# A change to a kernel

A Trainium2 kernel in Tile. Each change is traced through the code before it is run; then its result is given, and at the end why.

## The inputs

The reference program's inputs, by name, type and shape:

~~~text
x: float32 [8, 512, 256]
ctx_1024: float32 [8, 512, 256]
mask_1x1xSxS2_ik0: int32 [1, 1, 512, 512]
g_xattn: float32 [1]
g_ffn: float32 [1]
L0_xattn_wq: float32 [256, 256]
L0_xattn_bq: float32 [256]
L0_xattn_wk: float32 [256, 256]
L0_xattn_bk: float32 [256]
L0_xattn_wv: float32 [256, 256]
L0_xattn_bv: float32 [256]
L0_xattn_wo: float32 [256, 256]
L0_xattn_bo: float32 [256]
L0_ffn_router_w: float32 [256, 8]
L0_ffn_router_b: float32 [8]
L0_ffn_expert_up: float32 [8, 1024, 256]
L0_ffn_expert_down: float32 [8, 256, 1024]
~~~

## The kernel

This version passes the check below. Parts that the changes do not touch are left out, as marked.

~~~python
from collections import deque
from contextlib import ExitStack
import concourse.bass as bass
import concourse.tile as tile
from concourse import mybir
from concourse.ap import dram_disjoint_views
from concourse.masks import make_identity
from concourse._compat import with_exitstack
F32 = mybir.dt.float32
I32 = mybir.dt.int32
U32 = mybir.dt.uint32
BF16 = mybir.dt.bfloat16
AF = mybir.ActivationFunctionType
ALU = mybir.AluOpType
AX = mybir.AxisListType
PSUM = bass.MemoryType.PSUM
P = 128
B, S, D = 8, 512, 256
H, DH = 16, 16
E, FF = 8, 1024
DC = D // P
QT = S // P
FC = FF // P
EPS = 1e-5
NEG = -1e9
WINDOW = P
RSQRT_MAGIC = 1597463007.0
TOKENS = B * S
GROUP = 2 * P
PAIRS = 2 * TOKENS // GROUP
SINGLES = E
TABLE = TOKENS // GROUP
PARTS = (3, 6, B, B)
ENDS = [-(-(b * S * 2 - E * (GROUP - 1)) // GROUP) for b in PARTS[:2]] + [PAIRS]
SIZES = [ENDS[0], ENDS[1] - ENDS[0], ENDS[2] - ENDS[1], SINGLES]
OFTEN = SINGLES // 2
TABLES = E * TABLE + SIZES[2]
ENTRY = 16
FIELDS = 3
JOBS = [(k, n) for k in range(2) for n in range(SIZES[k])]
# ... lines 41 to 44 left out
MAIN = len(JOBS)
JOBS += [(3, n) for n in range(OFTEN, SINGLES)]
@with_exitstack
def flamingo_layer(ctx: ExitStack, tc: tile.TileContext, a: dict, out: bass.AP):
    nc = tc.nc
    const = ctx.enter_context(tc.tile_pool(name="const", bufs=1))
    keep = ctx.enter_context(tc.tile_pool(name="keep", bufs=1))
    def fixed(shape, name, dtype=F32):
        return const.tile(shape, dtype, tag=name, name=name)
    xs = {}
# ... lines 55 to 58 left out
    def token_rows(ap, b):
        return ap[b * S : (b + 1) * S, :].rearrange("(t p) d -> p t d", p=P)
    def load_x(b, pool=keep, queue=nc.sync):
        xs[b] = pool.tile([P, QT, D], F32, tag="x", name=f"x{b}", bufs=5 if b else 1)
        queue.dma_start(out=xs[b], in_=token_rows(a["x"], b))
    w = {}
    for n in ("wqT", "woT"):
        w[n] = fixed([P, DC, D], n)
    early = ExitStack()
    mk = early.enter_context(tc.tile_pool(name="mask", bufs=1))
    def load_mask(pool):
        t = pool.tile([P, QT, S], I32, tag="mask_i", name="mask_i")
        for i in range(QT):
            nc.sync.dma_start(out=t[:, i, :], in_=a["mask"][i * P : (i + 1) * P, :])
        return t
    mask_i = load_mask(mk)
    load_x(0, queue=nc.scalar)
# ... lines 76 to 83 left out
    tg = fixed([P, 2], "tg")
    def load_w(n):
        nc.sync.dma_start(out=w[n], in_=a[n].rearrange("(c p) d -> p c d", p=P))
    keys_i = mk.tile([P, S], I32, tag="keys_i", name="keys_i")
# ... lines 88 to 95 left out
    ones = fixed([P, P], "ones")
# ... lines 97 to 102 left out
    before = fixed([P, P], "before")
# ... lines 104 to 112 left out
    def clear_table(t):
        many = t.rearrange("p (n c) -> p n c", c=ENTRY)[:, : TABLES * GROUP // P // 11]
        nc.gpsimd.memset(many, 0)
        nc.gpsimd.memset(many[:, :, 0], TOKENS)
        nc.gpsimd.memset(many[:, :, 1], TOKENS - 1)
        n = many.shape[1]
        nc.sync.dma_start(
            out=table.rearrange("(p r n) c -> p r (n c)", p=P, n=n),
            in_=t[:, : n * ENTRY].unsqueeze(1).to_broadcast([P, TABLES * GROUP // P // n, n * ENTRY]),
        )
# ... lines 123 to 128 left out
    full_i = mk.tile([P, 2 * TABLE], I32, tag="full_i", name="full_i")
# ... lines 130 to 132 left out
    slot_i = mk.tile([P, max(SIZES)], I32, tag="slot_i", name="slot_i")
    nc.gpsimd.iota(slot_i, pattern=[[1, max(SIZES)]], base=0, channel_multiplier=0)
    slot = fixed([P, max(SIZES)], "slot")
    nc.gpsimd.tensor_copy(slot, slot_i)
    ones_b = mk.tile([P, P], BF16, tag="ones_b", name="ones_b")
# ... lines 138 to 141 left out
    filled = keep.tile([P, E], F32, tag="filled", name="filled")
    nc.vector.tensor_scalar(filled, iota, float(TOKENS), None, ALU.mult)
    half = fixed([P, 2], "half")
    ident_v = ident.rearrange("p (g r i) -> p g r i", r=2, i=DH)
    for r in range(2):
        tc.keep_in_program_order(nc.vector.tensor_reduce(half[:, r : r + 1], ident_v[:, :, r, :], AX.XY, ALU.add))
    tops = [fixed([P, QT, 2 * (P + DH)], f"tops{c}") for c in range(DC)]
    for t in tops:
        nc.gpsimd.memset(t, 0.0)
    def measure(small, jobs, pin=False):
        nm = "_".join(f"{which}{b}" for b, which in jobs)
        n = len(jobs) * QT
        said = {}
        def column(name, i=0):
            return small.tile([P, 2 * QT], F32, tag=name, name=f"{name}_{nm}_{i}", bufs=3)[:, :n]
        def look(k):
            if "mv" not in said:
                said["mv"] = small.tile([P, 2 * QT, 2], F32, tag="mv", name=f"mv_{nm}", bufs=2)
            for t in range(QT):
                st = small.tile([P, 6], F32, tag="st", name=f"st_{nm}_{k}_{t}", bufs=4)
                ins = nc.vector.bn_stats(st, xs[jobs[k][0]][:, t, :])
                if t == 0 and pin:
                    tc.keep_in_program_order(ins)
                nc.vector.bn_aggr(said["mv"][:, k * QT + t, :], st)
        def settle(pin=False):
            mv = said["mv"]
            v = column("var")
            ins = nc.vector.tensor_scalar(v, mv[:, :n, 1], EPS, None, ALU.add)
            if pin:
                tc.keep_in_program_order(ins)
            y = column("rstd")
            nc.vector.tensor_scalar(y.bitcast(I32), v.bitcast(I32), -0.5, RSQRT_MAGIC, ALU.mult, ALU.add)
            for i in range(3):
                yy = column("yy", i)
                nc.vector.tensor_tensor(yy, y, y, ALU.mult)
                hv = column("hv", i)
                nc.vector.scalar_tensor_tensor(hv, yy, -0.5, v, ALU.mult, ALU.mult)
                y2 = column("rstd", i + 1) if i < 2 else column("rstd_end")
                nc.vector.scalar_tensor_tensor(y2, hv, 1.5, y, ALU.add, ALU.mult)
                y = y2
            shift = column("shift")
            nc.vector.scalar_tensor_tensor(shift, mv[:, :n, 0], -1.0, y, ALU.mult, ALU.mult)
            said["rstd"], said["shift"] = y, shift
        return said, [lambda k=k: look(k) for k in range(len(jobs))], settle
    def shared(p2, small, bank):
        def layernorms(jobs, pin=False, measured=None):
            said, looks, settle = measured or measure(small, [job[:2] for job in jobs], pin)
            def own(k):
                b, which, dst = jobs[k]
                def scale(ts):
                    if ts[0] == 0:
                        said[k] = p2.tile([P, QT, D], F32, tag="xn", name=f"xn_{which}_{b}")
                    for t in ts:
                        at = k * QT + t
                        ins = nc.scalar.activation(
                            said[k][:, t, :], xs[b][:, t, :], AF.Identity,
                            bias=said["shift"][:, at : at + 1], scale=said["rstd"][:, at : at + 1],
                        )
                        if t == ts[0] and pin:
                            tc.keep_in_program_order(ins)
                def turn(c):
                    ps = bank(f"xnT_ps_{which}_{b}_{c}")
                    for t in range(QT):
                        nc.tensor.transpose(ps[:, t * P : (t + 1) * P], said[k][:, t, c * P : (c + 1) * P], ident)
                    nc.scalar.copy((dst() if callable(dst) else dst)[:, c, :], ps)
                return (
                    lambda: said[k], [lambda ts=ts: scale(ts) for ts in ((0, 1), (2, 3))],
                    [lambda c=c: turn(c) for c in range(DC)],
                )
            return looks, settle, [own(k) for k in range(len(jobs))]
        def over_e(ap):
            return ap.unsqueeze(2).to_broadcast([P, QT, E])
        def over_t(ap):
            return ap.unsqueeze(1).to_broadcast([P, QT, E])
        def finish(b):
            x2T = p2.tile([P, DC, S], F32, tag="xnT", name=f"x2T{b}", bufs=1)
            said = {}
            def t3(name, dtype=F32):
                return small.tile([P, QT, E], dtype, tag=name, name=f"{name}{b}", bufs=2)
            def t2(name):
                return small.tile([P, QT], F32, tag=name, name=f"{name}{b}", bufs=2)
            def keep_rows(xn):
                nc.sync.dma_start(out=token_rows(rows, b), in_=xn)
            def keep_x():
                nc.sync.dma_start(out=token_rows(out, b), in_=xs[b])
            def logits():
                ps = bank(f"route_ps{b}")[:, :P]
                for dc in range(DC):
                    for t in range(QT):
                        nc.tensor.matmul(
                            ps[32 * t : 32 * t + 32, :], lhsT=rw[:, dc, :], rhs=x2T[:, dc, t * P : (t + 1) * P],
                            start=(dc == 0), stop=(dc == DC - 1),
                        )
                said["lgT"] = small.tile([P, P], F32, tag="lgT", name=f"lgT{b}", bufs=1)
                nc.scalar.copy(said["lgT"], ps)
            def route():
                ps = bank(f"lg_ps{b}")[:, :P]
                nc.tensor.transpose(ps, said["lgT"], ident)
# ... lines 240 to 260 left out
                picks = small.tile([P, QT, 2, E], F32, tag="picks", name=f"picks{b}", bufs=2)
# ... lines 262 to 268 left out
            def place():
# ... lines 270 to 274 left out
                counts = small.tile([P, 2, QT, E], F32, tag="counts", name=f"counts{b}", bufs=2)
# ... lines 276 to 281 left out
                at = small.tile([P, QT, 2], F32, tag="at", name=f"at{b}", bufs=2)
# ... lines 283 to 299 left out
            def enter(t):
                for i in range(2):
                    nc.gpsimd.indirect_dma_start(
                        out=table_parts[2 * t + i][:, :],
                        out_offset=bass.IndirectOffsetOnAxis(ap=place_i[:, t, i : i + 1], axis=0),
                        in_=entries[:, b % 2, t % QT, i, :], in_offset=None,
                    )
            places = [place] + [lambda t=t: enter(t) for t in range(b * QT, (b + 1) * QT)]
            return x2T, keep_x, keep_rows, logits, route, places
        return layernorms, finish
    load_w("wqT")
    wkv = fixed([P, DC, 2 * D], "wkv")
    for i, n in enumerate(("wkT", "wvT")):
        nc.sync.dma_start(out=wkv[:, :, i * D : (i + 1) * D], in_=a[n].rearrange("(c p) d -> p c d", p=P))
        w[n] = wkv[:, :, i * D : (i + 1) * D]
    load_w("woT")
    own = fixed([P, 1], "own")
    tc.keep_in_program_order(nc.vector.tensor_copy(own, own_i))
    keys = mk.tile([P, S], F32, tag="keys", name="keys")
    tc.keep_in_program_order(nc.vector.tensor_copy(keys, keys_i))
    ahead = mk.tile([P, 2, S], F32, tag="ahead", name="ahead")
    tc.keep_in_program_order(nc.vector.tensor_scalar(ahead[:, 0, :], keys, -1.0, float(S), ALU.mult, ALU.add))
# ... lines 322 to 329 left out
    act = mk.tile([P, S], F32, tag="act", name="act")
    first = fixed([P, 1], "first")
    window = fixed([P, 1], "window")
    window_i = fixed([P, 1], "window_i", I32)
    near_i = fixed([P, 1], "near_i", I32)
    with early, tc.tile_pool(name="ps_mask", bufs=1, space=PSUM) as ps_mask:
        def column(name, n=1):
            return mk.tile([P, n], F32, tag=name, name=name)
        def bank_0(name):
            return ps_mask.tile([P, 512], F32, tag="g", name=name, bufs=5)
        dropped = mk.tile([P, QT, S], BF16, tag="dropped", name="dropped")
        def compare(t):
            ins = nc.vector.tensor_scalar(dropped[:, t, :], mask_i[:, t, :], 0.0, None, ALU.is_equal)
            tc.keep_in_program_order(ins)
        norms_0 = measure(const, [(0, "a")], True)
        compare(0)
        compare(1)
        norms_0[1][0]()
        compare(2)
        compare(3)
        n_ps = ps_mask.tile([P, S], F32, tag="n", name="n_ps")
        for t in range(QT):
            nc.tensor.matmul(n_ps, lhsT=ones_b, rhs=dropped[:, t, :], start=(t == 0), stop=(t == QT - 1))
        nc.vector.tensor_scalar(act, n_ps, float(S), None, ALU.is_lt)
        junk = column("junk", S)
        uneven, end = column("uneven"), column("end")
        def most(src, dst):
            return nc.vector.tensor_tensor_reduce(
                junk, src, act, scale=1.0, scalar=0.0, op0=ALU.mult, op1=ALU.max, accum_out=dst
            )
        most(ahead[:, 0, :], first)
# ... lines 361 to 363 left out
        at = nc.values_load(
            window_i[0:1, 0:1], engines=(mybir.EngineType.SP,), min_val=0, max_val=S - WINDOW,
            skip_runtime_bounds_check_because="it is the lesser of the first key and S - WINDOW",
        )
        def load_window(pool, b):
            t = pool.tile([P, DC, WINDOW], F32, tag="win", name=f"win{b}", bufs=3 if b else 1)
            nc.sync.dma_start(
                out=t, in_=a["ctxT"][b].rearrange("(c p) s -> p c s", p=P)[:, :, bass.ds(at, WINDOW)]
            )
            return t
        win = load_window(mk, 0)
        for dst, src in (
            (gates[:, 0:1], a["g_xattn"].partition_broadcast(P)),
# ... lines 377 to 382 left out
        ):
            tc.keep_in_program_order(nc.sync.dma_start(out=dst, in_=src))
        norms_0[2](True)
        kept = fixed([P, 1], "kept")
        here = fixed([P, 1], "here")
        tc.keep_in_program_order(nc.vector.tensor_scalar(here, own, window, None, ALU.add))
        eq = column("eq", S)
        nc.vector.tensor_scalar(eq, keys, here, None, ALU.is_equal)
        nc.vector.tensor_tensor_reduce(eq, eq, act, scale=1.0, scalar=0.0, op0=ALU.mult, op1=ALU.max, accum_out=kept)
        diag = column("diag", P)
        nc.vector.tensor_scalar(diag, ident, kept, None, ALU.mult)
        row_ps = ps_mask.tile([P, P], F32, tag="row", name="row_ps")
        nc.tensor.matmul(row_ps, lhsT=ones, rhs=diag, start=True, stop=True)
        lead = fixed([P, 1], "lead")
        nc.vector.tensor_tensor(lead, here, first, ALU.is_equal)
        drop = column("drop", P)
        nc.vector.tensor_scalar(drop, row_ps, -1.0, 1.0, ALU.mult, ALU.add)
        pick = fixed([P, P], "pick")
        nc.vector.scalar_tensor_tensor(pick, drop, lead, diag, ALU.mult, ALU.add)
        bks = fixed([P, 2, DC], "bks")
        for i in range(2):
            ins = nc.vector.tensor_scalar(bks[:, i, :], bk, half[:, 1 - i : 2 - i], None, ALU.mult)
            tc.keep_in_program_order(ins)
        bqs = fixed([P, DC], "bqs")
        tc.keep_in_program_order(nc.vector.tensor_scalar(bqs, bq, 1.0 / DH**0.5, None, ALU.mult))
        def keep_ones(t):
            tc.keep_in_program_order(nc.vector.tensor_scalar(t[:, :, DH:], t[:, :, DH:], kept, None, ALU.mult))
        keep_ones(vals[0])
        tc.keep_in_program_order(most(ahead[:, 1, :], end))
        most(n_ps, uneven)
        near = column("near")
        nc.vector.tensor_tensor(near, end, first, ALU.subtract)
        nc.vector.tensor_scalar(near, near, float(WINDOW), None, ALU.is_le)
        nc.vector.scalar_tensor_tensor(near, end, 1.0, near, ALU.is_ge, ALU.mult)
        nc.vector.scalar_tensor_tensor(near, uneven, 0.0, near, ALU.is_le, ALU.mult)
        tc.keep_in_program_order(nc.vector.tensor_copy(near_i, near))
        for t in vals[1:]:
            keep_ones(t)
        def project(b, pool, bank, xnT, win):
            q, k, km, v = made_of(b)
            said = {}
            def keys_values():
                ps = bank(f"kv_ps{b}")
                for dc in range(DC):
                    nc.tensor.matmul(
                        ps, lhsT=win[:, dc, :], rhs=wkv[:, dc, :], start=(dc == 0), stop=(dc == DC - 1)
                    )
                said["kn"] = pool.tile([P, D], F32, tag="kn", name=f"kn{b}", bufs=1)
                nc.scalar.copy(said["kn"], ps[:, :D])
                nc.scalar.activation(
                    v[:, :, :DH], ps[:, D:].rearrange("p (h d) -> p h d", d=DH), AF.Identity, scale=kept
                )
            def keys_T():
                ps = bank(f"k_ps{b}")
                for c in range(DC):
                    nc.tensor.matmul(
                        ps[:, c * WINDOW : (c + 1) * WINDOW], lhsT=said["kn"][:, c * P : (c + 1) * P], rhs=pick,
                        start=True, stop=True,
                    )
                for i in range(2):
                    for c in range(DC):
                        nc.scalar.activation(
                            k[:, c, i, :], ps[:, c * WINDOW : (c + 1) * WINDOW], AF.Identity,
                            bias=bks[:, i, c : c + 1], scale=half[:, 1 - i : 2 - i],
                        )
            def keys_less():
                for i in range(2):
                    ins = nc.scalar.activation(km[:, :, i, :], k[:, :, i, :], AF.Identity, bias=less[:, i : i + 1])
                    tc.keep_in_program_order(ins)
            def queries(c):
                ps = bank(f"q_ps{b}_{c}")
                for dc in range(DC):
                    nc.tensor.matmul(
                        ps, lhsT=w["wqT"][:, dc, c * P : (c + 1) * P], rhs=xnT[:, dc, :],
                        start=(dc == 0), stop=(dc == DC - 1),
                    )
                nc.scalar.activation(q[:, c, :], ps, AF.Identity, bias=bqs[:, c : c + 1], scale=1.0 / DH**0.5)
            return keys_values, keys_T, keys_less, [lambda c=c: queries(c) for c in range(DC)]
        def made_of(b):
            return qs[b % 2], ks[b % 2], kms[b % 2], vals[b % 3]
        xnT_0 = mk.tile([P, DC, S], F32, tag="xnT", name="n_xnT0")
        _, scales, turns = shared(mk, const, bank_0)[0]([(0, "a", xnT_0)], True, norms_0)[2][0]
        keys_values, keys_T, keys_less, queries = project(0, mk, bank_0, xnT_0, win)
        for step in (*scales, keys_values, *turns, keys_T, *queries, keys_less):
            step()
        tc.keep_in_program_order(nc.scalar.activation(tg, gates, AF.Tanh))
    def experts(pool, seen, half_bank, bank, row_bank):
        plans = pool("plan", 1)
# ... lines 471 to 474 left out
        def halves(s):
            return 1 if JOBS[s][0] == 3 else 2
        def plan(k):
# ... lines 478 to 481 left out
            def planned(shape, name, dtype=F32):
                return plans.tile(shape, dtype, tag=f"{name}{k}", name=f"{name}{k}")
            def scratch(shape, name):
                return plans.tile(shape, F32, tag=name, name=f"{name}{k}")
# ... lines 486 to 537 left out
        def planned_for(s):
            k, n = JOBS[s]
            return (*tables[k], n)
        def number(row, n, most):
            return nc.values_load(
                row[0:1, n : n + 1], engines=(mybir.EngineType.SP,), min_val=0, max_val=most,
                skip_runtime_bounds_check_because="it counts the experts or the lines that begin before a group",
            )
        def list_rows(s):
            _, line_i, listed, n = planned_for(s)
            w = halves(s)
            lines = E * 2 * TABLE // w + SIZES[JOBS[s][0]]
            line = number(line_i, n, lines - 1)
            nc.sync.dma_start(
                out=listed[:, n],
                in_=table[: lines * w * P].rearrange("(r h p) c -> p r h c", h=w, p=P)[
                    :, bass.ds(line, 1), :, :FIELDS
                ].rearrange("p o h c -> p (o h) c"),
            )
        def load(s):
            whose_i, _, _, n = planned_for(s)
            e = number(whose_i, n, E - 1)
            up = weights.tile([P, DC, FF], F32, tag="up", name=f"up{s}")
            down = weights.tile([P, FC, D], F32, tag="down", name=f"down{s}")
            nc.sync.dma_start(out=up, in_=a["upT"][bass.ds(e, 1)].rearrange("o (c p) f -> p (o c) f", p=P))
            nc.sync.dma_start(out=down, in_=a["downT"][bass.ds(e, 1)].rearrange("o (c p) d -> p (o c) d", p=P))
            loaded[s] = (up, down)
        def rows_of(src, s, h, dst):
            _, _, listed, n = planned_for(s)
            nc.gpsimd.indirect_dma_start(
                out=dst, out_offset=None, in_=src[: seen[JOBS[s][0]], :],
                in_offset=bass.IndirectOffsetOnAxis(ap=listed[:, n, h, 1:2], axis=0),
            )
        def fetch(s):
            xg = gather.tile([P, 2, D], F32, tag="xg", name=f"xg{s}")
            for h in range(halves(s)):
                rows_of(rows, s, h, xg[:, h, :])
            fetched[s] = xg
        def turn(s):
            xg, w = fetched.pop(s), halves(s)
            ps = row_bank(f"x_ps{s}").rearrange("p (c r) -> p c r", c=DC)
            for dc in range(DC):
                for h in range(w):
                    nc.tensor.transpose(ps[:, dc, h * P : (h + 1) * P], xg[:, h, dc * P : (dc + 1) * P], ident)
            xT = gather.tile([P, DC, GROUP], F32, tag="xT", name=f"xT{s}", bufs=2)
            nc.vector.tensor_copy(xT[:, :, : w * P], ps[:, :, : w * P])
            turned[s] = xT
        def go_up(s, f):
            up, xT, n = loaded[s][0], turned[s], halves(s) * P
            if f == 0:
                made[s] = hpool.tile([P, FC, GROUP], F32, tag="hT", name=f"hT{s}")
            ps = half_bank(f"h_ps{s}_{f}").rearrange("p (i r) -> p i r", i=2)
            for i in range(2):
                for dc in range(DC):
                    nc.tensor.matmul(
                        ps[:, i, :n], lhsT=up[:, dc, (f + i) * P : (f + i + 1) * P], rhs=xT[:, dc, :n],
                        start=(dc == 0), stop=(dc == DC - 1),
                    )
            nc.scalar.activation(made[s][:, f : f + 2, :n], ps[:, :, :n], AF.Gelu)
        def fetch_y(s):
            ys[s] = gather.tile([P, 2, D], F32, tag="y", name=f"y{s}", bufs=2)
            for h in range(halves(s)):
                rows_of(out, s, h, ys[s][:, h, :])
# ... lines 601 to 616 left out
        def ups(s):
            return [lambda f=f: go_up(s, f) for f in range(0, FC, 2)]
        def downs(s):
            return [lambda h=h: go_down(s, h) for h in range(halves(s))]
        def compute(s, end, first):
            steps = [lambda: fetch(s + 2)] if s + 2 < end else []
            if s > first:
# ... lines 624 to 652 left out
    def attend_near(att):
        pool = lambda name, bufs, **kw: att.enter_context(tc.tile_pool(name=name, bufs=bufs, **kw))
# ... lines 655 to 657 left out
        def bank(name):
            return ps_g.tile([P, 512], F32, tag="g", name=name)
        plans, list_rows, fetch, load, turn_rows, ups, fetch_y, downs, compute, compute_extra = experts(
            pool, [b * S for b in PARTS], lambda name: ps_s.tile([P, 512], F32, tag="s", name=name), bank,
            lambda name: ps_o.tile([P, 512], F32, tag="av", name=name),
        )
        p2 = pool("near2", 2)
        small = pool("near_small", 4)
        layernorms, finish = shared(p2, small, bank)
        wins = {}
        def load_win(b):
            wins[b] = load_window(p2, b)
        load_win(1)
        load_x(1, p2)
        def scale_out():
            bias_ps = bank("bias_ps")[:, :D]
            for c in range(DC):
                rows_c = p2.tile([P, P], F32, tag="bv_rows", name=f"bv_rows{c}", bufs=1)
                nc.vector.tensor_scalar(rows_c, ones, bvT[:, c : c + 1], None, ALU.mult)
                nc.tensor.matmul(bias_ps, lhsT=rows_c, rhs=w["woT"][:, c, :], start=(c == 0), stop=(c == DC - 1))
            nc.vector.tensor_tensor(bo, bias_ps, bo, ALU.add)
            nc.vector.tensor_scalar(bo, bo, tg[:, 0:1], None, ALU.mult)
            nc.vector.tensor_scalar(w["woT"], w["woT"], tg[:, 0:1], None, ALU.mult)
        def add_bias(b):
            nc.gpsimd.tensor_tensor(xs[b], xs[b], bo.unsqueeze(1).to_broadcast([P, QT, D]), ALU.add)
        def prepare(b):
            xnT[b] = p2.tile([P, DC, S], F32, tag="xnT", name=f"n_xnT{b}", bufs=1)
            keys_values, keys_T, keys_less, queries = project(b, p2, bank, xnT[b], wins[b])
            return keys_values, keys_T, keys_less, lambda: add_bias(b), queries
        def find_tops(b, c, tp):
            q, k = made_of(b)[:2]
            top = tops[c]
            ps = [ps_s.tile([P, 2, 2, WINDOW], F32, tag="s", name=f"t_ps{b}_{c}_{tp}_{j}") for j in range(4)]
# ... lines 691 to 704 left out
        def lower_tops(b, c, i):
            q = made_of(b)[0]
            if i == 0:
                lowered[b, c] = p2.tile([P, 2, S], F32, tag="ql", name=f"ql{b}_{c}")
            ps = bank(f"top_ps{b}_{c}_{i}")
            for t in range(QT):
                nc.tensor.transpose(ps[:, t * P : (t + 1) * P], tops[c][:, t, P * i : P * i + P], ident)
            nc.vector.scalar_tensor_tensor(
                lowered[b, c][:, i, :], q[:, c, :], half[:, 1 - i : 2 - i], ps, ALU.mult, ALU.add
            )
        def weights_T(b, c, i):
            km = made_of(b)[2]
            pT = p2.tile([P, 4, S], F32, tag="pT", name=f"n_pT{b}_{c}_{i}")
            ps = [ps_s.tile([P, S], F32, tag="s", name=f"w_ps{b}_{c}_{i}_{j}") for j in range(4)]
# ... lines 719 to 728 left out
        def weigh(b, c, i, pT):
            if i == 0:
                outs[b, c] = p2.tile([P, S // 32, 2, DH], F32, tag="o", name=f"n_o{b}_{c}", bufs=1)
            o, r = outs[b, c], 1 - i
            av = ps_o.tile([P, S], F32, tag="av", name=f"n_av{b}_{c}_{i}")
# ... lines 734 to 739 left out
            raw = p2.tile([P, S // 32, 2, DH], F32, tag="raw", name=f"raw{b}_{c}_{i}", bufs=1)
            nc.vector.transpose(raw.rearrange("p k i d -> p (k i d)"), av)
            inv = small.tile([P, S // 32], F32, tag="inv", name=f"inv{b}_{c}_{i}", bufs=2)
# ... lines 743 to 746 left out
            if i == 1:
                oT = p2.tile([P, S], F32, tag="oT", name=f"oT{b}_{c}")
                nc.vector.transpose(oT, o.rearrange("p k i d -> p (k i d)"))
                outs[b, c] = oT
        def project_out(b, ts):
            ps = bank(f"proj_ps_{b}_{ts[0]}").rearrange("p (t d) -> p t d", d=D)
            for t in ts:
                for c in range(DC):
                    nc.tensor.matmul(
                        ps[:, t - ts[0], :], lhsT=outs[b, c][:, t * P : (t + 1) * P], rhs=w["woT"][:, c, :],
                        start=(c == 0), stop=(c == DC - 1),
                    )
            mine = xs[b][:, ts[0] : ts[0] + len(ts), :]
            nc.vector.tensor_tensor(mine, ps, mine, ALU.add)
        normal = {}
        def normalize(*jobs):
            looks, settle, each = layernorms(jobs, True)
            for job, own in zip(jobs, each):
                normal[job[:2]] = own
            return looks, settle
        def between(old, new, next_):
            plan = {(g, n): [] for g in range(4) for n in range(3)}
            def put(g, n, *steps):
                plan[g, n] += steps
            jobs = []
# ... lines 772 to 779 left out
            if new is not None:
                keys_values, keys_T, keys_less, bias, queries = prepare(new)
                _, scales, turns = normal[new, "a"]
                put(0, 2 if new == 1 else 0, keys_values)
                put(0, 1, *scales)
                put(1, 1, *turns, keys_T)
                put(3, 0, keys_less)
                put(2, 0, queries[0])
                put(2, 1, queries[1])
                if new == 2:
                    put(0, 2, scale_out)
                    put(1, 0, lambda: add_bias(0))
                    put(1, 2, lambda: add_bias(1))
                if new > 1:
                    put(2, 0, bias)
            if next_ is not None:
                put(0, 2, looks[-1])
            if old is not None:
                rows_f, scales, turns = normal[old, "f"]
                put(0, 1, lambda: project_out(old, (0, 1)))
                put(1, 0, lambda: project_out(old, (2, 3)), keep_x)
                put(1, 1, looks[0])
            if jobs:
                put(1, 2, settle)
            if old is not None:
                put(2, 0, *scales)
                put(2, 2, lambda: keep_rows(rows_f()))
                put(3, 0, *turns)
                put(3, 1, logits)
                put(3, 2, route)
# ... lines 810 to 813 left out
        def begin():
            for s in range(2):
                list_rows(s)
            for s in range(2):
                fetch(s)
                load(s)
            for s in range(2, SIZES[0]):
                list_rows(s)
# ... lines 822 to 837 left out
        DONE = 4
        xnT, later = {}, deque()
        looks, settle = normalize((1, "a", lambda: xnT[1]))
        for step in (*looks, settle):
            step()
        behind = None
        for b in range(-1, B):
            if b + 3 < B:
                load_x(b + 3, p2)
            if b + 3 < B:
                load_win(b + 3)
            if b == -1:
                clear_table(p2.tile([P, S], I32, tag="raw", name="none", bufs=1))
# ... lines 851 to 887 left out
        (place, enter, _), (last, enter_last, counts) = later
        mixed = [step for pair in zip(rest, [place, *enter] + [wait] * len(rest)) for step in pair]
        spread = [step for one in enter_last for step in (one, wait, wait)]
        queue = deque([*mixed, wait, last, *spread, *counts])
        for s in range(DONE, MAIN):
# ... lines 893 to 897 left out
    def attend_anywhere(att):
        pool = lambda name, bufs, **kw: att.enter_context(tc.tile_pool(name=name, bufs=bufs, **kw))
        p2 = pool("att2", 2)
        p4 = pool("att4", 3)
        small = pool("small", 4)
# ... lines 903 to 906 left out
        def bank(name):
            return ps_g.tile([P, 512], F32, tag="g", name=name)
        layernorms, finish = shared(p2, small, bank)
        ctxs = {}
        def divide(b, c, r, av, o):
            said = {}
            def fetch():
                said["raw"] = p2.tile([P, S], F32, tag="raw", name=f"raw_{b}_{c}_{r}")
                nc.scalar.copy(said["raw"], av)
            def turn():
                ps = bank(f"o_ps_{b}_{c}_{r}")
                for t in range(QT):
                    nc.tensor.transpose(ps[:, t * P : (t + 1) * P], said["raw"][:, t * P : (t + 1) * P], ident)
                parts = ps.rearrange("p (t j i) -> p t j i", t=QT, i=2 * DH)
                rinv = small.tile([P, QT, 4], F32, tag="rinv", name=f"rinv_{b}_{c}_{r}")
                nc.vector.reciprocal(rinv, parts[:, :, :, DH])
                nc.vector.tensor_tensor(
                    o[c].rearrange("p t (j r) d -> p t j r d", r=2)[:, :, :, r, :], parts[:, :, :, :DH], rinv.unsqueeze(3).to_broadcast([P, QT, 4, DH]), ALU.mult,
                )
            return [fetch, turn]
        def project_out(b, t, o):
            said = {}
            def turn():
                ps = bank(f"oT_ps_{b}_{t}")
                for c in range(DC):
                    nc.tensor.transpose(ps[:, c * P : (c + 1) * P], o[c][:, t].rearrange("p h d -> p (h d)"), ident)
                oT = p2.tile([P, DC, P], F32, tag="oT", name=f"oT_{b}_{t}")
                nc.scalar.copy(oT.rearrange("p c q -> p (c q)"), ps[:, :D])
                said["oT"] = oT
            def add():
                ps = bank(f"proj_ps_{b}_{t}")
                for c in range(DC):
                    nc.tensor.matmul(
                        ps[:, :D], lhsT=said["oT"][:, c, :], rhs=w["woT"][:, c, :],
                        start=(c == 0), stop=(c == DC - 1),
                    )
                y = p2.tile([P, D], F32, tag="y", name=f"y_{b}_{t}")
                nc.vector.tensor_tensor(y, ps[:, :D], bo, ALU.add)
                nc.vector.scalar_tensor_tensor(
                    xs[b][:, t, :], y, tg[:, 0:1], xs[b][:, t, :], ALU.mult, ALU.add
                )
            return [turn, add]
        def load_ctx(b):
            t = p2.tile([P, DC, S], F32, tag="ctxT", name=f"ctxT{b}")
            nc.sync.dma_start(out=t, in_=a["ctxT"][b].rearrange("(c p) s -> p c s", p=P))
            ctxs[b] = t
        vals = [vpool.tile([P, QT, H, 2 * DH], F32, tag=f"v{i}", name=f"v{i}") for i in range(2)]
# ... lines 954 to 956 left out
        clear_table(p2.tile([P, S], I32, tag="raw", name="none"))
        mask_i = load_mask(p2)
        negm = vpool.tile([P, QT, S], F32, tag="negm", name="negm")
        qscale = vpool.tile([P, 2, S], F32, tag="qscale", name="qscale")
        nc.vector.tensor_scalar(negm, mask_i, 0.0, NEG, ALU.is_equal, ALU.mult)
        some = vpool.tile([P, QT], F32, tag="some", name="some")
# ... lines 963 to 965 left out
        for t in range(QT):
            diag = small.tile([P, P], F32, tag="diag", name=f"diag{t}")
# ... lines 968 to 972 left out
        def prepare(b):
            xnT = p2.tile([P, DC, S], F32, tag="xnT", name=f"xnT{b}", bufs=1)
            kT = p2.tile([P, DC, S], F32, tag="kT", name=f"kT{b}")
            q = p2.tile([P, 2, DC, S], F32, tag="q", name=f"q{b}")
            v = vals[b % 2]
            qkv[b] = (q, kT, v)
            ctxT = ctxs[b]
            def project(wt, src, c, name):
                ps = bank(f"{name}_ps_{b}_{c}")
                for dc in range(DC):
                    nc.tensor.matmul(
                        ps, lhsT=w[wt][:, dc, c * P : (c + 1) * P], rhs=src[:, dc, :],
                        start=(dc == 0), stop=(dc == DC - 1),
                    )
                return ps
            def keys(c):
                ps = project("wkT", ctxT, c, "k")
                nc.scalar.activation(kT[:, c, :], ps, AF.Identity, bias=bk[:, c : c + 1])
            def queries(c):
                ps = project("wqT", xnT, c, "q")
                for r in range(2):
                    nc.vector.scalar_tensor_tensor(
                        q[:, r, c, :], ps, bq[:, c : c + 1], qscale[:, r, :], ALU.add, ALU.mult
                    )
            def values(t):
                ps = bank(f"v_ps_{b}_{t}")
                for dc in range(DC):
                    nc.tensor.matmul(
                        ps[:, :D], lhsT=ctxT[:, dc, t * P : (t + 1) * P], rhs=w["wvT"][:, dc, :],
                        start=(dc == 0), stop=(dc == DC - 1),
                    )
                nc.vector.tensor_tensor(
                    v[:, t, :, :DH], ps[:, :D].rearrange("p (h d) -> p h d", d=DH),
                    bv.rearrange("p (h d) -> p h d", d=DH), ALU.add,
                )
            (look,), settle, ((_, scales, turns),) = layernorms([(b, "a", xnT)])
            return (
                [lambda c=c: keys(c) for c in range(DC)]
                + [look, settle, *scales, *turns]
                + [lambda c=c: queries(c) for c in range(DC)]
                + [lambda t=t: values(t) for t in range(QT)]
            )
        def end(b):
            x2T, keep_x, keep_rows, logits, route, place = finish(b)
            (look,), settle, ((normal, scales, turns),) = layernorms([(b, "f", x2T)])
            return [keep_x, look, settle, *scales, lambda: keep_rows(normal()), *turns, logits, route, *place]
        def scores(b, h, t):
# ... lines 1020 to 1022 left out
            ps = ps_s.tile([P, S], F32, tag="s", name=f"s_{b}_{h}_{t}")
# ... lines 1024 to 1027 left out
            pe = p4.tile([P, S], F32, tag="pe", name=f"pe_{b}_{h}_{t}", bufs=5)
            nmax = small.tile([P, 1], F32, tag="nmax", name=f"nmax_{b}_{h}_{t}", bufs=6)
# ... lines 1030 to 1034 left out
        def turn_weights(b, h, t, pe, pT, on_vector):
            ps = bank(f"pT_ps_{b}_{h}_{t}")
            for k in range(QT):
                nc.tensor.transpose(ps[:, k * P : (k + 1) * P], pe[:, k * P : (k + 1) * P], ident)
            src = ps.rearrange("p (k q) -> p k q", q=P)
            dst = pT[:, :, t * P : (t + 1) * P]
            if on_vector:
                nc.vector.tensor_copy(dst, src)
            else:
                nc.scalar.copy(dst, src)
        def weigh(b, h, k, pT, av):
            lo = 32 * ((h % 8) // 2)
            nc.tensor.matmul(
                av[lo : lo + 32, :], lhsT=qkv[b][2][:, k, h, :], rhs=pT[:, k, :], start=(k == 0), stop=(k == QT - 1)
            )
        BEHIND = 2
        GROUPS = [(c, r) for c in range(2) for r in range(2)]
# ... lines 1052 to 1054 left out
        def second_stage(n):
            b, h, t, pe = scored.popleft()
            if t == 0:
                open_tiles["pT"] = p2.tile([P, QT, S], F32, tag="pT", name=f"pT_{b}_{h}")
            pT = open_tiles["pT"]
            turn_weights(b, h, t, pe, pT, n % 3 == 0)
            if t == QT - 1:
                weighing.extend((b, h, k, pT) for k in range(QT))
        def third_stage():
            b, h, k, pT = weighing.popleft()
            if k == 0 and h % 8 < 2:
                open_tiles["av"] = ps_av.tile([P, S], F32, tag="av", name=f"av_{b}_{h}")
            av = open_tiles["av"]
            weigh(b, h, k, pT, av)
            if k == QT - 1 and h % 8 >= 6:
                if (h // 8, h % 2) == GROUPS[0]:
                    open_tiles["o"] = [
                        p2.tile([P, QT, H // 2, DH], F32, tag=f"o{c}", name=f"o{b}_{c}", bufs=1) for c in range(2)
# ... lines 1073 to 1081 left out
        for step in prepare(0):
            step()
        n = 0
        for b in range(B):
            if b + 1 < B:
                load_x(b + 1, p2)
# ... lines 1088 to 1117 left out
    with which.Else():
        with ExitStack() as att:
            attend_anywhere(att)
        with ExitStack() as exp:
            pool = lambda name, bufs, **kw: exp.enter_context(tc.tile_pool(name=name, bufs=bufs, **kw))
            ps_h, ps_g = pool("ps_h", 4, space=PSUM), pool("ps_e", 4, space=PSUM)
            plans, list_rows, fetch, load, turn_rows, _, _, _, compute, compute_extra = experts(
                pool, [TOKENS] * len(PARTS),
                lambda name: ps_h.tile([P, 512], F32, tag="h", name=name),
                *[lambda name: ps_g.tile([P, 512], F32, tag="e", name=name)] * 2,
# ... lines 1128 to 1140 left out
def kernel(**inputs):
# ... lines 1142 to 1144 left out
    def flat(name, *shape):
        return np.ascontiguousarray(inputs[name]).reshape(*shape)
    def turned(name, *axes):
        return np.ascontiguousarray(np.asarray(inputs[name]).transpose(*axes))
# ... lines 1149 to 1169 left out
    for name, v in given.items():
        arrays[f"in_{name}"] = v
        args[name] = nc.dram_tensor(f"in_{name}", v.shape, mybir.dt.from_np(v.dtype), kind="ExternalInput").ap()
    out = nc.dram_tensor("out_0", (B * S, D), F32, kind="ExternalOutput").ap()
# ... lines 1174 to 1178 left out
~~~

## The check

Each version is built for the chip and then run in the instruction-level simulator with its race detector on. The run must end, and the outputs must be finite and agree with the reference within bounds. A version can fail by a data race, a semaphore race, a deadlock, NaN or inf, wrong values, a read of memory that it has not written, or a refusal by the build. The simulator fills memory that was never written with NaN and refuses most reads of bytes that still belong to an earlier tile. Tile gives a tile its slot at its first write; tiles of one tag take their slots in the order in which the code first writes them, while other ready work may be reordered; a deadlock over slots is found when the kernel is built.

## Change 1, to the kernel above

~~~diff
--- before.py
+++ after.py
@@ -1,5 +1,6 @@
 from collections import deque
 from contextlib import ExitStack
+from itertools import islice
 import concourse.bass as bass
 import concourse.tile as tile
 from concourse import mybir
@@ -59,7 +60,8 @@
     def token_rows(ap, b):
         return ap[b * S : (b + 1) * S, :].rearrange("(t p) d -> p t d", p=P)
     def load_x(b, pool=keep, queue=nc.sync):
-        xs[b] = pool.tile([P, QT, D], F32, tag="x", name=f"x{b}", bufs=5 if b else 1)
+        pool, bufs = (keep, 2) if b % 6 < 2 else (pool, 4)
+        xs[b] = pool.tile([P, QT, D], F32, tag="x", name=f"x{b}", bufs=bufs)
         queue.dma_start(out=xs[b], in_=token_rows(a["x"], b))
     w = {}
     for n in ("wqT", "woT"):
@@ -147,7 +149,9 @@
         tc.keep_in_program_order(nc.vector.tensor_reduce(half[:, r : r + 1], ident_v[:, :, r, :], AX.XY, ALU.add))
     tops = [fixed([P, QT, 2 * (P + DH)], f"tops{c}") for c in range(DC)]
     for t in tops:
-        nc.gpsimd.memset(t, 0.0)
+        nc.scalar.activation(
+            t.rearrange("p t x -> p (t x)"), ones[:, :1].to_broadcast([P, QT * 2 * (P + DH)]), AF.Identity, scale=0.0
+        )
     def measure(small, jobs, pin=False):
         nm = "_".join(f"{which}{b}" for b, which in jobs)
         n = len(jobs) * QT
@@ -163,29 +167,35 @@
                 if t == 0 and pin:
                     tc.keep_in_program_order(ins)
                 nc.vector.bn_aggr(said["mv"][:, k * QT + t, :], st)
-        def settle(pin=False):
+        def settle_ops():
             mv = said["mv"]
             v = column("var")
-            ins = nc.vector.tensor_scalar(v, mv[:, :n, 1], EPS, None, ALU.add)
-            if pin:
-                tc.keep_in_program_order(ins)
+            yield lambda: nc.vector.tensor_scalar(v, mv[:, :n, 1], EPS, None, ALU.add)
             y = column("rstd")
-            nc.vector.tensor_scalar(y.bitcast(I32), v.bitcast(I32), -0.5, RSQRT_MAGIC, ALU.mult, ALU.add)
+            yield lambda: nc.vector.tensor_scalar(y.bitcast(I32), v.bitcast(I32), -0.5, RSQRT_MAGIC, ALU.mult, ALU.add)
             for i in range(3):
                 yy = column("yy", i)
-                nc.vector.tensor_tensor(yy, y, y, ALU.mult)
+                yield lambda y=y, yy=yy: nc.vector.tensor_tensor(yy, y, y, ALU.mult)
                 hv = column("hv", i)
-                nc.vector.scalar_tensor_tensor(hv, yy, -0.5, v, ALU.mult, ALU.mult)
+                yield lambda yy=yy, hv=hv: nc.vector.scalar_tensor_tensor(hv, yy, -0.5, v, ALU.mult, ALU.mult)
                 y2 = column("rstd", i + 1) if i < 2 else column("rstd_end")
-                nc.vector.scalar_tensor_tensor(y2, hv, 1.5, y, ALU.add, ALU.mult)
+                yield lambda y=y, y2=y2, hv=hv: nc.vector.scalar_tensor_tensor(y2, hv, 1.5, y, ALU.add, ALU.mult)
                 y = y2
             shift = column("shift")
-            nc.vector.scalar_tensor_tensor(shift, mv[:, :n, 0], -1.0, y, ALU.mult, ALU.mult)
             said["rstd"], said["shift"] = y, shift
+            yield lambda: nc.vector.scalar_tensor_tensor(shift, mv[:, :n, 0], -1.0, y, ALU.mult, ALU.mult)
+        def settle(pin=False, many=None):
+            if "ops" not in said:
+                said["ops"] = settle_ops()
+            for op in islice(said["ops"], many):
+                ins = op()
+                if pin:
+                    tc.keep_in_program_order(ins)
         return said, [lambda k=k: look(k) for k in range(len(jobs))], settle
     def shared(p2, small, bank):
         def layernorms(jobs, pin=False, measured=None):
-            said, looks, settle = measured or measure(small, [job[:2] for job in jobs], pin)
+            said, looks, settle_all = measured or measure(small, [job[:2] for job in jobs], pin)
+            settle = lambda pin=False: settle_all(pin)
             def own(k):
                 b, which, dst = jobs[k]
                 def scale(ts):
@@ -312,7 +322,6 @@
     for i, n in enumerate(("wkT", "wvT")):
         nc.sync.dma_start(out=wkv[:, :, i * D : (i + 1) * D], in_=a[n].rearrange("(c p) d -> p c d", p=P))
         w[n] = wkv[:, :, i * D : (i + 1) * D]
-    load_w("woT")
     own = fixed([P, 1], "own")
     tc.keep_in_program_order(nc.vector.tensor_copy(own, own_i))
     keys = mk.tile([P, S], F32, tag="keys", name="keys")
@@ -342,15 +351,16 @@
             ins = nc.vector.tensor_scalar(dropped[:, t, :], mask_i[:, t, :], 0.0, None, ALU.is_equal)
             tc.keep_in_program_order(ins)
         norms_0 = measure(const, [(0, "a")], True)
-        compare(0)
-        compare(1)
+        settle_0 = norms_0[2]
         norms_0[1][0]()
-        compare(2)
-        compare(3)
+        for t in range(QT):
+            compare(t)
+            settle_0(True, 2)
+        settle_0(True, 2)
         n_ps = ps_mask.tile([P, S], F32, tag="n", name="n_ps")
         for t in range(QT):
             nc.tensor.matmul(n_ps, lhsT=ones_b, rhs=dropped[:, t, :], start=(t == 0), stop=(t == QT - 1))
-        nc.vector.tensor_scalar(act, n_ps, float(S), None, ALU.is_lt)
+        tc.keep_in_program_order(nc.vector.tensor_scalar(act, n_ps, float(S), None, ALU.is_lt))
         junk = column("junk", S)
         uneven, end = column("uneven"), column("end")
         def most(src, dst):
@@ -366,12 +376,15 @@
             skip_runtime_bounds_check_because="it is the lesser of the first key and S - WINDOW",
         )
         def load_window(pool, b):
-            t = pool.tile([P, DC, WINDOW], F32, tag="win", name=f"win{b}", bufs=3 if b else 1)
+            t = pool.tile([P, DC, WINDOW], F32, tag="win", name=f"win{b}", bufs=3 if b > 1 else 1)
             nc.sync.dma_start(
                 out=t, in_=a["ctxT"][b].rearrange("(c p) s -> p c s", p=P)[:, :, bass.ds(at, WINDOW)]
             )
             return t
         win = load_window(mk, 0)
+        settle_0(True)
+        load_x(1)
+        wins = {1: load_window(const, 1)}
         for dst, src in (
             (gates[:, 0:1], a["g_xattn"].partition_broadcast(P)),
             (gates[:, 1:2], a["g_ffn"].partition_broadcast(P)),
@@ -382,7 +395,7 @@
             (bv, a["bv"].partition_broadcast(P)),
         ):
             tc.keep_in_program_order(nc.sync.dma_start(out=dst, in_=src))
-        norms_0[2](True)
+        load_w("woT")
         kept = fixed([P, 1], "kept")
         here = fixed([P, 1], "here")
         tc.keep_in_program_order(nc.vector.tensor_scalar(here, own, window, None, ALU.add))
@@ -395,8 +408,16 @@
         nc.tensor.matmul(row_ps, lhsT=ones, rhs=diag, start=True, stop=True)
         lead = fixed([P, 1], "lead")
         nc.vector.tensor_tensor(lead, here, first, ALU.is_equal)
+        tc.keep_in_program_order(most(ahead[:, 1, :], end))
+        tc.keep_in_program_order(most(n_ps, uneven))
+        near = column("near")
+        nc.vector.tensor_tensor(near, end, first, ALU.subtract)
+        nc.vector.tensor_scalar(near, near, float(WINDOW), None, ALU.is_le)
+        nc.vector.scalar_tensor_tensor(near, end, 1.0, near, ALU.is_ge, ALU.mult)
+        nc.vector.scalar_tensor_tensor(near, uneven, 0.0, near, ALU.is_le, ALU.mult)
+        tc.keep_in_program_order(nc.vector.tensor_copy(near_i, near))
         drop = column("drop", P)
-        nc.vector.tensor_scalar(drop, row_ps, -1.0, 1.0, ALU.mult, ALU.add)
+        tc.keep_in_program_order(nc.vector.tensor_scalar(drop, row_ps, -1.0, 1.0, ALU.mult, ALU.add))
         pick = fixed([P, P], "pick")
         nc.vector.scalar_tensor_tensor(pick, drop, lead, diag, ALU.mult, ALU.add)
         bks = fixed([P, 2, DC], "bks")
@@ -408,14 +429,6 @@
         def keep_ones(t):
             tc.keep_in_program_order(nc.vector.tensor_scalar(t[:, :, DH:], t[:, :, DH:], kept, None, ALU.mult))
         keep_ones(vals[0])
-        tc.keep_in_program_order(most(ahead[:, 1, :], end))
-        most(n_ps, uneven)
-        near = column("near")
-        nc.vector.tensor_tensor(near, end, first, ALU.subtract)
-        nc.vector.tensor_scalar(near, near, float(WINDOW), None, ALU.is_le)
-        nc.vector.scalar_tensor_tensor(near, end, 1.0, near, ALU.is_ge, ALU.mult)
-        nc.vector.scalar_tensor_tensor(near, uneven, 0.0, near, ALU.is_le, ALU.mult)
-        tc.keep_in_program_order(nc.vector.tensor_copy(near_i, near))
         for t in vals[1:]:
             keep_ones(t)
         def project(b, pool, bank, xnT, win):
@@ -439,8 +452,8 @@
                         ps[:, c * WINDOW : (c + 1) * WINDOW], lhsT=said["kn"][:, c * P : (c + 1) * P], rhs=pick,
                         start=True, stop=True,
                     )
-                for i in range(2):
-                    for c in range(DC):
+                for c in range(DC):
+                    for i in range(2):
                         nc.scalar.activation(
                             k[:, c, i, :], ps[:, c * WINDOW : (c + 1) * WINDOW], AF.Identity,
                             bias=bks[:, i, c : c + 1], scale=half[:, 1 - i : 2 - i],
@@ -463,7 +476,7 @@
         xnT_0 = mk.tile([P, DC, S], F32, tag="xnT", name="n_xnT0")
         _, scales, turns = shared(mk, const, bank_0)[0]([(0, "a", xnT_0)], True, norms_0)[2][0]
         keys_values, keys_T, keys_less, queries = project(0, mk, bank_0, xnT_0, win)
-        for step in (*scales, keys_values, *turns, keys_T, *queries, keys_less):
+        for step in (*scales, *turns, queries[0], keys_values, keys_T, queries[1], keys_less):
             step()
         tc.keep_in_program_order(nc.scalar.activation(tg, gates, AF.Tanh))
     def experts(pool, seen, half_bank, bank, row_bank):
@@ -664,15 +677,12 @@
         p2 = pool("near2", 2)
         small = pool("near_small", 4)
         layernorms, finish = shared(p2, small, bank)
-        wins = {}
         def load_win(b):
             wins[b] = load_window(p2, b)
-        load_win(1)
-        load_x(1, p2)
         def scale_out():
             bias_ps = bank("bias_ps")[:, :D]
             for c in range(DC):
-                rows_c = p2.tile([P, P], F32, tag="bv_rows", name=f"bv_rows{c}", bufs=1)
+                rows_c = small.tile([P, P], F32, tag="lgT", name=f"bv_rows{c}", bufs=1)
                 nc.vector.tensor_scalar(rows_c, ones, bvT[:, c : c + 1], None, ALU.mult)
                 nc.tensor.matmul(bias_ps, lhsT=rows_c, rhs=w["woT"][:, c, :], start=(c == 0), stop=(c == DC - 1))
             nc.vector.tensor_tensor(bo, bias_ps, bo, ALU.add)
@@ -782,10 +792,16 @@
                 _, scales, turns = normal[new, "a"]
                 put(0, 2 if new == 1 else 0, keys_values)
                 put(0, 1, *scales)
-                put(1, 1, *turns, keys_T)
-                put(3, 0, keys_less)
-                put(2, 0, queries[0])
-                put(2, 1, queries[1])
+                if new == 1:
+                    put(1, 1, *turns)
+                    put(2, 1, keys_T)
+                    put(3, 1, queries[0])
+                    put(3, 2, queries[1], keys_less)
+                else:
+                    put(1, 1, *turns, keys_T)
+                    put(3, 0, keys_less)
+                    put(2, 0, queries[0])
+                    put(2, 1, queries[1])
                 if new == 2:
                     put(0, 2, scale_out)
                     put(1, 0, lambda: add_bias(0))
@@ -793,14 +809,14 @@
                 if new > 1:
                     put(2, 0, bias)
             if next_ is not None:
-                put(0, 2, looks[-1])
+                put(*((2, 2) if old is None else (0, 2)), looks[-1])
             if old is not None:
                 rows_f, scales, turns = normal[old, "f"]
                 put(0, 1, lambda: project_out(old, (0, 1)))
                 put(1, 0, lambda: project_out(old, (2, 3)), keep_x)
                 put(1, 1, looks[0])
             if jobs:
-                put(1, 2, settle)
+                put(*((3, 1) if old is None else (1, 2)), settle)
             if old is not None:
                 put(2, 0, *scales)
                 put(2, 2, lambda: keep_rows(rows_f()))
@@ -844,7 +860,6 @@
         for b in range(-1, B):
             if b + 3 < B:
                 load_x(b + 3, p2)
-            if b + 3 < B:
                 load_win(b + 3)
             if b == -1:
                 clear_table(p2.tile([P, S], I32, tag="raw", name="none", bufs=1))
@@ -1084,7 +1099,8 @@
         n = 0
         for b in range(B):
             if b + 1 < B:
-                load_x(b + 1, p2)
+                if b:
+                    load_x(b + 1, p2)
                 load_ctx(b + 1)
             if b == 0:
                 steps.extend(prepare(1))
~~~

### Trace

1. Hunks in order.
- Imports `islice`.
- `load_x`: tag "x" for b = 0, 1, 6, 7 goes to `keep` with bufs=2; b = 2..5 go to the caller's pool with bufs=4.
- `tops` cleared by a ScalarE activation, scale 0, from `ones[:, :1]` broadcast.
- `settle` becomes a generator `settle_ops` consumed through `islice`; tags var, rstd, yy, hv, rstd_end, shift.
- `layernorms` wraps settle.
- `load_w("woT")` moves later.
- Batch-0 `look`, then `compare` interleaved with settle pieces; `act` pinned.
- `load_window`: bufs 1 for b ≤ 1; `load_x(1)` and win1 (in `const`) move before the branch.
- The `near` block moves ahead of `drop`.
- `keys_T` loops swapped; batch-0 step order changed.
- `wins`, `load_win(1)`, `load_x(1, p2)` removed from `attend_near`.
- `rows_c` takes tag "lgT" in `small`.
- `between`: new positions for new == 1 and old None.
- Two `if b + 3 < B` merged.
- `attend_anywhere` skips `load_x(1, p2)`.

2. The generator. It yields 2 + 3×3 + 1 = 12 ops. Batch 0 takes 4×2 = 8, then 2, then `settle_0(True)` takes the last 2. `islice` with a stop of 2 pulls exactly 2 items, so none is lost. `said["mv"]` is read at the first pull, after `norms_0[1][0]()`. `y` is rebound in the loop, but op 2 runs before the generator resumes, and the loop lambdas bind defaults. The last lambda sees the final `y`. `said["rstd"]` is set at pull 12, before `scales` are called. Tag "rstd" has three tiles for three slots. Pinning every op follows code order on VectorE, where each input is produced earlier.

3. `tops` clear. Output `[128, 4×288 = 1152]` fp32 in SBUF; ScalarE may read and write SBUF, and 1152 is far below its free-size limit. The result is 0×in, zero only if `ones` is finite. The write of `ones` is left out (lines 97 to 102); it is allocated above this point and is named for the value 1. The step-0 input stays inside column 0 of each partition.

4. The moved `near` block reads `ahead[:, 1, :]`, `act`, `n_ps`, `first`, `end`, `uneven`. `act` and `first` are written above; `end` and `uneven` are written by the two `most` calls that open the block. It needs nothing from `drop`, `pick` or `bks`. `woT` is first read by `scale_out` or `project_out`, both inside the branches, after the new `load_w`.

5. Batch-0 order: scales, turns (write `xnT_0`), queries[0], keys_values (writes `kn`), keys_T, queries[1], keys_less (reads `k`). Every reader follows its writer. Tag "g" has 5 slots for 6 tiles: q_ps0_1 waits on xnT_ps c=0, freed by its `scalar.copy`, which is earlier on ScalarE. The `keys_T` swap writes the same four slices.

6. Does the x ring in `keep` close in `attend_near`? Loads: x2 at trip b=-1, x3 at 0, x4 at 1, x5 at 2, x6 at 3, x7 at 4. The old ring had x1..x7 in 5 slots: x6 waited for x1's release, x7 for x2's, both on `nc.sync`. Now x2..x5 fill 4 slots with no wait, x6 takes x0's slot and x7 takes x1's. Each wait is on a batch one earlier than before, so no reader is newly placed behind the load. In `attend_anywhere` x6 loads at trip 5 and x7 at trip 6, long after batches 0 and 1. The release of x0 and x1 now happens inside an `If`/`Else` block for tiles written outside it, with the same slots reused inside. How that is handled is left open here; the printed lines show no cycle of their own.

7. `xs` is a Python dict shared by both branches. `attend_near` is traced first and rebinds xs[2..7]; xs[0] and xs[1] keep the tiles loaded before the branch. `attend_anywhere` calls `prepare(1)` at b == 0 on xs[1], which now holds data from the early `load_x(1)`. It rebinds xs[2] at trip 1 before use. Tiles x0, x1 have readers in both branches, and x6, x7 are allocated once per branch, four later tiles for the two slots; only one branch runs.

8. Windows. win0 lives in `mk`, win1 in `const`, each alone under tag "win" with one slot. `wins` is a local of `flamingo_layer`, seen by `attend_near` as a closure. In `p2`, win2, 3, 4 take three slots; win5 (trip 2) waits for win2, as it did in the old ring, where win4 also waited for win1. The load of win1 uses `at` on the SP queue, the engine that holds it.

9. Tag "lgT" in `near_small`, one slot: bv_rows0, bv_rows1, then lgT0.. . `scale_out` sits at (0, 2) of the plan with new == 2, `logits` at (3, 1) of a plan with old not None. `project_out(0)` needs the scaled `woT`, so `scale_out` precedes the first `logits`. bv_rows1 waits for matmul c=0, which is issued before it; lgT0 waits for matmul c=1. Both shapes are `[P, P]` fp32, bufs=1.

10. `between` with new == 1. turns (1,1) before queries (3,1), (3,2); keys_values (0,2), keys_T (2,1), keys_less (3,2) in order. With old None: `looks[-1]` at (2,2), `settle` at (3,1), and the scales of next_ run in the following plan. If a plan had old None and no next_, `jobs` would be empty and `settle` is not put. With old None, a plan that has a next_ still has look before settle. The interleaving with the attention steps is left out (lines 851 to 887), so whether batch 1's `find_tops` is traced before slot (3,1) cannot be read from the printed code.

11. Space. In `attend_near`: old x 4 KiB + 20 KiB, new 8 + 16; win1 adds 1 KiB in `const`; `bv_rows` gives back 512 B. Net +512 B. In `attend_anywhere`: net +1 KiB. In the early phase and the Else experts phase: +5 KiB, since `keep` stays open. The totals need pool sizes that are left out, so no sum can be formed; moving `rows_c` to a shared tag suggests the near branch is tight.

12. Weighing. No printed line gives a fault certain on any schedule. The riskiest new access is x6 overwriting x0's slot in `keep`; the release after `keep_x` and the last norm of batch 0 orders it, and that point comes one batch earlier than the release the old load waited on. Remaining risks: a slot deadlock across the branch, a space refusal by about 1 KiB, and late q/k for batch 1 in the left-out loop. A pass is the forecast.

Verdict before the run: it passes the check (chance of passing: 66 in 100).

### Result

The version deadlocked.

~~~text
DeadlockException: Deadlock detected!
Tile groups1_3488 (needed by I-3489, InstMemset from kernel.py::510) is waiting for a slot of tag 'groups' of pool 'plan' (bufs=1); all of that tag's slots are held by groups0_2119.
Tile x6_1582 (needed by I-1583, InstDMACopy from kernel.py::65) is waiting for a slot of tag 'x' of pool 'keep' (bufs=2); all of that tag's slots are held by x0_75, x1_229.
If the tiles on a line above must be live at the same time, raise bufs= for their tag or give some of them another tag.
  line 1190, in kernel: with tile.TileContext(nc) as tc:
~~~

## Trying a fix

The message says that x6 wants one of the two slots of tag "x" in `keep`, both held by x0 and x1. In change 1, `b % 6 < 2` sends x6 and x7 there. Both branches read x0 and x1, and `attend_anywhere` is traced after x6, so x0 likely cannot be released before the `Else` block, while x6 stands inside the `If`. The groups1 line, in `plan` with bufs=1 held by groups0, is likely a consequence. A repair must give batches 6 and 7 room without waiting for the release of x0 or x1. Four slots in `p2` are likely too few: the pinned look at x6 would precede the last reads of x2. A fifth costs 4 KiB. Writing into the tiles x0 and x1 themselves needs only ordering after their readers, as `scale_out` already does with `w["woT"]`.

~~~diff
--- before.py
+++ after.py
@@ -61,6 +61,9 @@
         return ap[b * S : (b + 1) * S, :].rearrange("(t p) d -> p t d", p=P)
     def load_x(b, pool=keep, queue=nc.sync):
-        pool, bufs = (keep, 2) if b % 6 < 2 else (pool, 4)
-        xs[b] = pool.tile([P, QT, D], F32, tag="x", name=f"x{b}", bufs=bufs)
+        if b > 5:
+            xs[b] = xs[b - 6]
+        else:
+            pool, bufs = (keep, 2) if b < 2 else (pool, 4)
+            xs[b] = pool.tile([P, QT, D], F32, tag="x", name=f"x{b}", bufs=bufs)
         queue.dma_start(out=xs[b], in_=token_rows(a["x"], b))
     w = {}
~~~

x0 and x1 fill the two slots of `keep`, x2 to x5 the four of `p2`, and no tile of tag "x" waits for a slot. The DMA for batch 6 or 7 waits for the earlier accesses of the same tile. Space stays at the changed total. The `Else` block reads tiles that the `If` block rewrote in the trace, as it does `w["woT"]`. A hidden space refusal, or a second cycle behind groups1, remains the main risk. Chance of passing: 77 in 100.

The patched version passed the check.

The run confirms that tag "x" caused the stall: with those lines alone changed, both messages went. It does not by itself show where the release falls; that follows from Tile's rules on releases and `If` blocks, given below. That four slots in `p2` are too few, and the order of looks behind it, are guesses at left-out lines. The patch cures the fault and keeps two slots in `keep` and four in `p2`; nothing was run on a chip.

## Why change 1 failed

The deciding rule is Tile's: a tile is released after all its accessors, and an `If` block is scheduled as one unit. A reader under `which.Else()` therefore keeps the slot taken throughout the first branch. Before the change x0 stood alone in `keep`, and x1 to x7 lived in each branch's own `p2`, so no branch asked for a slot held from outside it.

On a chip. The build stops while the instructions are being ordered, so no program exists and nothing reaches a chip.

The trace in hindsight. Step 6 reached the place and did not close it: "The release of x0 and x1 now happens inside an `If`/`Else` block for tiles written outside it". Step 7 held the refuting fact, "Tiles x0, x1 have readers in both branches", and set it aside with "only one branch runs". That holds at run time, but slots are assigned at build time, over the readers of both branches. The printed `prepare(0)` in `attend_anywhere` and the coming `prepare(1)`, set against `load_x(b + 3, p2)` in `attend_near`, show x6 needing a slot before those readers are scheduled.

Step 6's "no reader is newly placed behind the load" is false for the same reason, and so is its "the printed lines show no cycle of their own". Step 6's "Each wait is on a batch one earlier than before" is false in `attend_near`, where the wait is for the readers under `which.Else()`. Step 12's "the release after `keep_x` and the last norm of batch 0 orders it" names a release that does not occur there, and its "No printed line gives a fault certain on any schedule" falls with it. The space risk of step 11 did not arise in the patched version, which keeps the x and window sizes of change 1.

To carry over. When a change makes tiles allocated inside an `If` or `Else` branch share a pool and tag with tiles written before the branch, list every reader of the outer tiles, in both branches and after them. If a reader stands in code after the block that allocates the inner tiles, such as under `Else` for tiles allocated in the `If` block, count the outer slots as held for that whole block and check that `bufs` still covers the inner tiles.
